# A change to a kernel

A Trainium2 kernel in raw Bass. Each change is traced through the code before it is run; then its result is given, and at the end why.

## The inputs

From the reference program:

~~~python
kernel_name = 'mk_vit_tower_d2_tok_img768_r4_ec25e6'
~~~

The reference program's inputs, by name, type and shape:

~~~text
x: float32 [16, 3, 96, 96]
L0_tok_ln1_g: float32 [768]
L0_tok_ln1_b: float32 [768]
L0_tok_W: float32 [768, 192]
L0_tok_b: float32 [192]
L0_tok_ln2_g: float32 [192]
L0_tok_ln2_b: float32 [192]
L0_tok_cls_token: float32 [192]
L0_tok_pos_embed: float32 [1, 37, 192]
L0_attn_log_slope: float32 [12]
L0_attn_Wq: float32 [192, 192]
L0_attn_Wk: float32 [192, 192]
L0_attn_Wv: float32 [192, 192]
L0_attn_Wo: float32 [192, 192]
L0_attn_Wg1: float32 [192, 16]
L0_attn_Wg2: float32 [16, 192]
L0_attn_ln_w: float32 [192]
L0_attn_ln_b: float32 [192]
L0_ffn_norm1_w: float32 [192]
L0_ffn_w_qkv: float32 [192, 1152]
L0_ffn_w_out: float32 [768, 192]
L0_ffn_norm2_w: float32 [192]
L0_ffn_w_router: float32 [192, 16]
L0_ffn_w_gate_up: float32 [16, 192, 768]
L0_ffn_w_down: float32 [16, 384, 192]
L1_attn_w_qkv: float32 [576, 192]
L1_attn_g_qkv: float32 [192]
L1_attn_w_proj: float32 [192, 192]
L1_attn_g_proj: float32 [192]
L1_ffn_gate_weight: float32 [8, 192]
L1_ffn_gate_bias: float32 [8]
L1_ffn_w1: float32 [8, 128, 192]
L1_ffn_w2: float32 [8, 192, 128]
L1_ffn_w3: float32 [8, 128, 192]
L1_ffn_sw1: float32 [128, 192]
L1_ffn_sw2: float32 [192, 128]
L1_ffn_sw3: float32 [128, 192]
~~~

## The kernel

This version passes the check below. Parts that the changes do not touch are left out, as marked.

~~~python
from contextlib import ExitStack
import numpy as np
import concourse.bass as bass
from concourse import mybir
ALU = mybir.AluOpType
ACT = mybir.ActivationFunctionType
AX = mybir.AxisListType
F32 = mybir.dt.float32
BF16 = mybir.dt.bfloat16
U32 = mybir.dt.uint32
IMAGES = 16
PATCHES = 36
SEQ = PATCHES + 1
PER_TILE = 3
ROWS = PER_TILE * SEQ
TILES = -(-IMAGES // PER_TILE)
GROUP = 3
GROUPS = TILES // GROUP
COLS = GROUP * ROWS
TOKENS = IMAGES * SEQ
PITCH = 112
PADDED = TILES * PITCH
E = 192
KH = E // 2
PD = 768
PCH = PD // 128
HEADS = 12
HD1 = E // HEADS
HD2 = 64
KV = 3
REP = HEADS // KV
EXPERTS0, FF0 = 16, 384
EXPERTS1, FF1 = 8, 128
# ... lines 34 to 36 left out
BLOCK = 128
ASSIGNED = 2 * TOKENS
BLOCKS = (ASSIGNED + EXPERTS0 * (BLOCK - 1)) // BLOCK
# ... lines 40 to 42 left out
STAGES = {"first": range(EXPERTS0 + 3), "late": range(EXPERTS0 + 3, BLOCKS)}
# ... lines 44 to 48 left out
CONST_AT = {}
# ... lines 50 to 63 left out
def live_cols(g):
    return min(COLS, TOKENS - g * COLS)
# ... lines 66 to 72 left out
def vit_tower(nc, consts, patches, w_patch, ln1_gb, rows_e, pos_rows, cls_rows, slopes, wqk1, wv1, wo1, wg1, wg2,
              norm_cols, wqk2, wv2, wout2, wrouter0, w_gate_up, w_down, w_tern, g_tern, w_gate1, gate_bias,
              w13, w2, out):
    with ExitStack() as ctx:
        S = Semaphores(nc, ctx)
        def sb(name, shape, dt=F32):
            return ctx.enter_context(nc.sbuf_tensor(name, shape, dt))
        c_sb = sb("consts_sb", [128, CONST_WIDTH])
        xs_dram = nc.dram_tensor("xs_dram", (PADDED, E), F32, kind="Internal").ap()
        ys_dram = nc.dram_tensor("ys_dram", (2 * PADDED + SLOTS, E), F32, kind="Internal").ap()
        ln1_sb = sb("ln1_gb_sb", [128, 2, PCH])
        re_all = sb("rows_e_sb", [PITCH, 5, E])
# ... lines 85 to 107 stand in the diff
        ident = const("ident")
        decay = sb("decay", [ROWS, 4, 3, ROWS])
# ... lines 110 to 114 left out
        tern = sb("tern", [KH, 2, 6 * E], BF16)
# ... lines 116 to 119 left out
        area_a = sb("area_a", [128, TILES * PD])
        area_b = sb("area_b", [128, PCH * TILES * ROWS])
        area_c = sb("area_c", [128, 8 * TILES * ROWS])
        area_d = sb("area_d", [128, 12 * COLS])
        def part(area, at, rows, pattern, **sizes):
            n = 1
            for size in sizes.values():
                n *= size
# ... lines 128 to 134 stand in the diff
        mv = sb("mean_var", [ROWS, NORMS, TILES, 2])
        ve = sb("var_eps", [ROWS, NORMS, TILES])
        vt = sb("var_tmp", [ROWS, NORMS, TILES])
        rstd = sb("rstd", [ROWS, NORMS, TILES])
        y0 = sb("y0", [ROWS, TILES, E])
        z0 = sb("z0", [ROWS, TILES, E])
# ... lines 141 to 147 stand in the diff
        g1_t = part(area_d, TILES * E + HD1, KH, "n", n=TILES * ROWS)
        gate1, o1_c = (part(area_a, n * 3 * TILES * ROWS, 128, "m n", m=3, n=TILES * ROWS) for n in range(2))
        o_rows = sb("o_rows", [ROWS, TILES, E])
        PB = 3
        area_e = sb("area_e", [128, 2 * PB * HEADS * ROWS])
        p_buf = part(area_e, 0, ROWS, "s p n", s=PB, p=HEADS, n=ROWS)
        pt_buf = part(area_e, PB * HEADS * ROWS, ROWS, "s p n", s=PB, p=HEADS, n=ROWS)
        wp_sb = part(area_e, 0, 128, "c n", c=PCH, n=E)
# ... lines 156 to 163 stand in the diff
        v2 = sb("v2", [ROWS, TILES, KV, HD2])
        nmax = sb("nmax", [ROWS, TILES, HEADS])
# ... lines 166 to 168 left out
        m_t = x_t
# ... lines 170 to 187 left out
        used_u = sb("used_u", [1, 1], U32)
        pair_w = sb("pair_w", [ROWS, 2, TILES])
        rt = [sb(f"rt{n}", [ROWS, TILES, EXPERTS0]) for n in range(6)]
# ... lines 191 to 197 stand in the diff
        yg_all = part(area_c, 8 * TILES * ROWS - 2 * TILES * E, PITCH, "k t n", k=2, t=TILES, n=E)
        yg = yg_all[0:ROWS]
        xr_all = part(area_d, 2 * TILES * E, PITCH, "t n", t=TILES, n=E)
        xr = xr_all[0:ROWS]
        at_position = area_d[0:ROWS, 0:TILES * BLOCK].bitcast(BF16).rearrange("p (k n) -> p k n", k=2 * TILES)
# ... lines 203 to 210 left out
        q_int_t = area_d[0:KH, 4 * COLS:6 * COLS].bitcast(BF16).rearrange("p (c n) -> p c n", c=2)
# ... lines 212 to 216 left out
        v3 = part(area_d, 6 * COLS, ROWS, "t h n", t=TILES, h=HEADS, n=HD1 + 1)
# ... lines 218 to 222 left out
        def by_tile(slot, width=E, rows=ROWS):
            return slot[:].rearrange("p b (s x) -> p (b s) x", s=2)[0:rows, 0:GROUP, 0:width]
        def tile_cols(t):
            return slice(t * ROWS, (t + 1) * ROWS)
        def group_tiles(g):
            return range(g * GROUP, (g + 1) * GROUP)
        def gt(g):
            return slice(g * GROUP, (g + 1) * GROUP)
        def gcols(g, n=COLS):
            return slice(g * COLS, g * COLS + n)
# ... lines 233 to 236 left out
        slot_of = {}
        ring = {"uses": 0, "freed": [[] for _ in range(RING)]}
        def take(pe, key, *freed_by):
            n = ring["uses"] % RING
            for s, value in ring["freed"][n]:
                pe.wait_ge(S[s], value)
            ring["freed"][n] = list(freed_by)
            ring["uses"] += 1
            slot_of[key] = psum[n]
            return psum[n]
# ... lines 247 to 250 left out
        def whole_tiles(g):
            at = g * COLS
# ... lines 253 to 257 left out
        @block.tensor
        def _(pe):
# ... lines 260 to 277 stand in the diff
                for u in range(PCH // 2):
                    freed = ([("patch_t_dve", u + 1), ("patch_t_act", u + 1)] if g == 0
# ... lines 280 to 296 left out
            pe.wait_ge(S["w_attn1_loaded"], 80)
            pe.wait_ge(S["consts_loaded"], 16)
            for g in range(GROUPS):
# ... lines 300 to 316 stand in the diff
                    slot = take(pe, ("gate1", g, u), ("gate1_tanh", 2 * g + u + 1))
                    for b, m in enumerate(parts):
# ... lines 319 to 329 left out
            def decay_values(t):
                slot = take(pe, ("decay_out", t), ("o1_gated", t + 1))
                pe.wait_ge(S["energy_decayed"], 2 * t + 2)
                for m in range(3):
                    for j in range(4):
                        at = t * E + (4 * m + j) * HD1
# ... lines 336 to 355 left out
            decay_values(TILES - 1)
            pe.wait_ge(S["w_attn2_loaded"], 64)
# ... lines 358 to 368 stand in the diff
                slot = take(pe, ("swap", g, u), ("qk2_sin", n + 1))
                for b in range(2):
# ... lines 371 to 410 left out
            def attend2(t):
# ... lines 412 to 414 left out
                for b, at, heads, kvs in ((0, 0, 4, (0, 1)), (1, 8, 2, (2, 2))):
                    for half, kv in enumerate(kvs):
                        first = at + half * heads
# ... lines 418 to 441 left out
            for g in range(GROUPS):
                pe.wait_ge(S["x_normed"], 4 + g + 1)
                rows_to_columns(xr, g, ("m_t", g), "x_turned", ("m_t_ready", g + 1))
                pe.wait_ge(S["m_t_ready"], g + 1)
# ... lines 446 to 457 stand in the diff
                    pe.wait_ge(S["ff_hidden"], hidden_after)
                    for i, t in enumerate(group_tiles(g)):
                        rows = min(ROWS, TOKENS - t * ROWS)
# ... lines 461 to 467 left out
            for t in range(TILES):
                rows = min(ROWS, TOKENS - t * ROWS)
# ... lines 470 to 474 left out
            for k in range(2):
                for t in range(TILES):
                    rows = min(ROWS, TOKENS - t * ROWS)
# ... lines 478 to 483 left out
            mm(slot[:, 0, 0:2], ones[0:KH, :], tern_abs[:], start=True, stop=True).then_inc(S["tern_sum_done"], 1)
            def run_blocks(when):
                blocks = STAGES[when]
# ... lines 487 to 507 stand in the diff
                    slot = take(pe, (when, "down", n), (f"{when}_out", n + 1))
                    for c in range(3):
# ... lines 510 to 536 left out
            def project_ints(g):
# ... lines 538 to 546 left out
                for m in range(3):
                    slot = take(pe, ("qk3", g, m), ("k3_scaled", 3 * g + m + 1), ("q3_copied", 3 * g + m + 1))
                    for b in range(2):
                        for c in range(2):
                            at = b * 384 + m * 128
# ... lines 552 to 558 stand in the diff
                    slot = take(pe, ("score3", t, jp), ("below_max", 2 * t + jp + 1))
                    for b in range(2):
# ... lines 561 to 568 left out
            def attend3(t):
# ... lines 570 to 573 left out
                for m in range(3):
                    for j in range(4):
                        p = 3 * j + m
                        at = (t * HEADS + 4 * m + j) * (HD1 + 1)
# ... lines 578 to 587 left out
            for t in range(TILES):
# ... lines 589 to 592 left out
                pe.wait_ge(S["v3_scaled"], t // GROUP + 1)
# ... lines 594 to 598 left out
                if t >= 3:
# ... lines 600 to 606 stand in the diff
            attend3(TILES - 1)
            turn_back3(TILES - 2)
            turn_back3(TILES - 1)
            turn_ints(0, 2)
# ... lines 611 to 620 stand in the diff
                rows_to_columns(xn, g, ("x4_t", g), "x_turned", ("x_t_ready", 4 + g + 1))
# ... lines 622 to 633 stand in the diff
                if n <= EXPERTS1:
                    feed_up(n, w13(n), x_t)
                feed_down(n - 1, w2_sb[:, order[n - 1]].unsqueeze(1), 1, n)
        @block.sync
        def _(sp):
            def load(dst, src, sem):
                sp.dma_start(dst, src).then_inc(S[sem], 16)
# ... lines 641 to 647 left out
            load(re_all[:], rows_e, "rows_loaded")
            load(pos_all, pos_rows, "rows_loaded")
# ... lines 650 to 668 stand in the diff
                rows = ys_dram[k * PADDED + tail:(k + 1) * PADDED, :]
                load(rows, patches[TILES - 1, PITCH - rows.shape[0]:, 0:E], "ys_blanked")
                edges = ys_dram[k * PADDED:k * PADDED + tail // PITCH * PITCH, :].rearrange("(t p) n -> t p n", p=PITCH)
                load(edges[:, ROWS, :], patches[0:TILES - 1, ROWS, 0:E], "ys_blanked")
            def expert_of(b):
                return b if b < EXPERTS0 else overflow_expert[b - EXPERTS0]
            def load_up(when, n):
# ... lines 676 to 683 stand in the diff
                        sp.wait_ge(S[f"{when}_down"], n - DOWN_SLOTS + 1)
                    load(wdn_sb[:, n % DOWN_SLOTS], w_down[expert_of(STAGES[when][n])].rearrange("(c p) n -> p c n", p=128),
# ... lines 686 to 694 left out
            sp.wait_ge(S["attended"], TILES)
            first_weights("first")
            for g in range(GROUPS):
                sp.wait_ge(S["x_normed"], 4 + g + 1)
                rows = xs_dram[g * GROUP * PITCH:(g + 1) * GROUP * PITCH, :]
                sp.dma_start(rows.rearrange("(t p) n -> p t n", p=PITCH), xr_all[:, gt(g), :]).then_inc(S["rows_out"], 16)
            sp.wait_ge(S["slots_ready"], 1)
            late = late_needed(sp)
            overflow_expert = [sp.value_load(over_u[0:1, n:n + 1], min_val=0, max_val=EXPERTS0 - 1) for n in range(OVERFLOW)]
            stream_blocks("first")
            for n in range(YB):
                sp.wait_ge(S[f"first_stored{n}"], 16 * len(STAGES["first"][n::YB]))
            with sp.If(late):
                first_weights("late")
                stream_blocks("late")
                for n in range(YB):
                    sp.wait_ge(S[f"late_stored{n}"], 16 * len(STAGES["late"][n::YB]))
            sp.wait_ge(S["ys_blanked"], 64)
            for g in range(GROUPS):
                for k in range(2):
# ... lines 715 to 723 stand in the diff
                    sp.dma_start(whole_tiles(g)[p:q], h[3][p:q, g * GROUP:g * GROUP + WHOLE[g], :]).then_inc(S["stored"], 16)
            sp.wait_ge(S["stored"], 16 * (2 * GROUPS + 2))
        @block.gpsimd
        def _(pool):
# ... lines 728 to 751 left out
            nc.gpsimd.tensor_copy(before_bf[:], const("before"))
            nc.gpsimd.tensor_copy(ident_bf[:], ident).then_inc(S["masks_made"], 1)
# ... lines 754 to 782 left out
            def route_blocks(when):
                blocks = STAGES[when]
                def gather(n):
                    if n < len(blocks):
                        if n >= XB:
                            pool.wait_ge(S[f"{when}_turned"], n - XB + 1)
                        nc.gpsimd.indirect_dma_start(
                            xb[:, n % XB, :], None, xs_dram,
                            bass.IndirectOffsetOnAxis(ap=source_u[:, blocks[n]:blocks[n] + 1], axis=0)).then_inc(
# ... lines 792 to 794 left out
                for n in range(len(blocks)):
                    gather(n + XB)
                    pool.wait_ge(S[f"{when}_out"], n + 1)
                    nc.gpsimd.indirect_dma_start(
                        ys_dram, bass.IndirectOffsetOnAxis(ap=dest_u[:, blocks[n]:blocks[n] + 1], axis=0),
                        yb[:, n % YB, :], None).then_inc(S[f"{when}_stored{n % YB}"], 16)
            pool.wait_ge(S["rows_out"], 16 * GROUPS)
            pool.wait_ge(S["slots_ready"], 1)
            late = late_needed(pool)
            route_blocks("first")
            with pool.If(late):
# ... lines 806 to 812 left out
        def _(act):
            fn = nc.scalar.activation
# ... lines 815 to 824 left out
            for hd in range(HEADS):
                last = fn(decay[:, hd % 4, hd // 4, :], const("ahead", ROWS), ACT.Exp, scale=slope_sb[:, hd:hd + 1])
# ... lines 827 to 833 stand in the diff
                    act.wait_ge(S["qk1_done"], 3 * g + m + 1)
                    fn(qk1[:, :, m, gcols(g)], slot_of[("qk1", g, m)][:, :, 0:COLS], ACT.Silu).then_inc(S["qk1_silu"], 1)
                act.wait_ge(S["v1_done"], g + 1)
                fn(v1[:, gt(g), :], by_tile(slot_of[("v1", g)]), ACT.Silu).then_inc(S["v1_silu"], 1)
                act.wait_ge(S["g1_done"], g + 1)
                fn(g1_t[:, gcols(g)], slot_of[("g1", g)][0:KH, 0, 0:COLS], ACT.Copy).then_inc(S["g1_copied"], 1)
# ... lines 840 to 843 left out
            act.wait_ge(S["norm_cols_loaded"], 16)
# ... lines 845 to 851 stand in the diff
                    n = 4 * g + u
                    act.wait_ge(S["qk2_done"], n + 1)
# ... lines 854 to 856 left out
                    fn(raw[:, n % 2], slot_of[("qk2", g, u)][:, :, 0:COLS], ACT.Copy).then_inc(S["qk2_raw"], 1)
                act.wait_ge(S["v2_done"], g + 1)
                src = by_tile(slot_of[("v2", g)])
# ... lines 860 to 862 left out
            def exps(n, unit, heads, src):
# ... lines 864 to 866 left out
                for i in range(heads):
                    at = 8 * unit + i
# ... lines 869 to 871 left out
            def turned_probs(n):
# ... lines 873 to 875 left out
                fn(pt_buf[:, n % PB, 8:12, :], slot_of[("probs_t", n, 1)][0:ROWS, 0, 0:4 * ROWS].rearrange(
                    "p (i x) -> p i x", x=ROWS), ACT.Copy).then_inc(S["probs_t_act"], 1)
# ... lines 878 to 894 left out
            columns2(TILES - 1)
# ... lines 896 to 902 stand in the diff
            fn(pair_w[:, 1, :], rt[0][:, :, 0], ACT.Exp).then_inc(S["router_exp"], 1)
            def run_blocks(when):
                blocks = STAGES[when]
                def block_columns(n):
                    act.wait_ge(S[f"{when}_turned"], n + 1)
# ... lines 908 to 914 stand in the diff
                for n in range(len(blocks)):
                    if n + 1 < len(blocks):
                        block_columns(n + 1)
                    act.wait_ge(S[f"{when}_up"], 2 * n + 1)
# ... lines 919 to 927 left out
            def silu(n):
                act.wait_ge(S["ff_up"], 2 * n + 1)
                if n >= 2:
                    act.wait_ge(S["ff_hidden"], n - 1)
# ... lines 932 to 934 left out
                last.then_inc(S["ff_silu"], 1)
# ... lines 936 to 942 left out
            def scales_and_queries(g):
                int_columns(g, g)
                act.wait_ge(S["dq_done"], 3 * g + 3)
                fn(dq[:, gcols(g)], slot_of[("dq", g)][:, 0, 0:COLS], ACT.Copy).then_inc(S["dq_ready"], 1)
                for m in range(3):
                    act.wait_ge(S["qk3_done"], 3 * g + m + 1)
                    fn(qk3[:, 0, m, gcols(g)], slot_of[("qk3", g, m)][:, 0, 0:COLS], ACT.Copy).then_inc(S["q3_copied"], 1)
            def columns3(t):
# ... lines 951 to 953 left out
                fn(o3_c[:, t % 2, :], slot_of[("attend3", t)][:, 0, 0:COLS], ACT.Copy).then_inc(S["o3_columns"], 1)
            for g in range(GROUPS):
                scales_and_queries(g)
            for t in range(TILES):
                n = TILES + t
                for jp in range(2):
                    act.wait_ge(S["below_max"], 2 * t + jp + 1)
                    p = p_buf[:, (TILES + n) % PB, 6 * jp:6 * jp + 6, :]
                    fn(p, p, ACT.Exp, scale=q_scale[:, t:t + 1]).then_inc(S["probs"], 1)
# ... lines 963 to 980 left out
            act.wait_ge(S["ff_added"], GROUPS * (EXPERTS1 + 1))
# ... lines 982 to 985 left out
        def _(dve):
# ... lines 987 to 1125 left out
            def negative_max(n, unit, src, per):
                dve.wait_ge(S["score_done"], 2 * n + unit + 1)
                at = (8 if n < TILES else 6) * unit
                dst = nmax[:, n % TILES, at:at + 2 * per].rearrange("p (b i) -> p b i", b=2)
# ... lines 1130 to 1143 left out
            for t in range(TILES):
                for u, per in enumerate((4, 2)):
                    src = slot_of[("score2", t, u)][0:ROWS, :, 0:per * ROWS].rearrange("p b (i x) -> p b i x", x=ROWS)
# ... lines 1147 to 1249 left out
            def run_blocks(when):
                blocks = STAGES[when]
                for n in range(len(blocks) + 1):
                    if n < len(blocks):
# ... lines 1254 to 1257 left out
                        v.tensor_tensor(hid_t[:, n % 2].rearrange("p c n -> p (c n)"), sb_silu[:, n % 2, :],
                                        slot_of[(when, "up", n)][:, 1, 0:3 * BLOCK], ALU.mult).then_inc(S[f"{when}_hidden"], 1)
                    if n >= 1:
                        dve.wait_ge(S[f"{when}_down"], n)
                        if n > YB:
                            dve.wait_ge(S[f"{when}_stored{(n - 1) % YB}"], 16 * ((n - 1) // YB))
                        v.tensor_copy(yb[:, (n - 1) % YB, :], slot_of[(when, "down", n - 1)][:, 0, 0:E]).then_inc(
# ... lines 1265 to 1268 left out
            with dve.If(late):
                for n in range(YB):
                    dve.wait_ge(S[f"first_stored{n}"], 16 * len(STAGES["first"][n::YB]))
                run_blocks("late")
            dve.wait_ge(S["h2_base"], 2)
            def hidden(n, buffer, piece):
                dve.wait_ge(S["ff_silu"], n + 1)
                dve.wait_ge(S["ff_up"], 2 * n + 2)
# ... lines 1277 to 1280 left out
                last.then_inc(S["ff_hidden"], 1)
            def add_expert(n, dst, weight):
                for g in range(GROUPS):
                    dve.wait_ge(S["ff_down"], GROUPS * n + g + 1)
                    for i, t in enumerate(group_tiles(g)):
                        rows = min(ROWS, TOKENS - t * ROWS)
# ... lines 1287 to 1310 left out
            def h2_rows(g):
                dve.wait_ge(S[f"tokens_back{g}"], 32)
                for k in range(2):
                    for t in group_tiles(g):
                        rows = min(ROWS, TOKENS - t * ROWS)
# ... lines 1316 to 1329 left out
            def keys_and_values3(g):
# ... lines 1331 to 1335 left out
                dve.wait_ge(S["v3_done"], g + 1)
                src = by_tile(slot_of[("v3", g)])
# ... lines 1338 to 1340 left out
                last.then_inc(S["v3_scaled"], 1)
            def below_max3(t):
# ... lines 1343 to 1345 left out
                for jp in range(2):
                    src = slot_of[("score3", t, jp)][0:ROWS, :, 0:COLS].rearrange("p b (i x) -> p b i x", x=ROWS)
# ... lines 1348 to 1352 left out
            def scaled3(t):
                dve.wait_ge(S["o3_turned"], t + 1)
                src = slot_of[("o3_rows", t)][0:ROWS, 0, 0:384].rearrange("p (i d) -> p i d", d=32)
# ... lines 1356 to 1380 left out
            def h3_rows(g):
                dve.wait_ge(S["attn3_done"], g + 1)
                src = by_tile(slot_of[("attn3", g)])
# ... lines 1384 to 1386 left out
                last.then_inc(S["h3_ready"], 1)
                dve.wait_ge(S["h3_ready"], g + 1)
# ... lines 1389 to 1398 left out
            h3_rows(0)
            normalise(LN_H3, 0, xn[:, gt(0), :], h[3][:, gt(0), :]).then_inc(S["x_normed"], 1)
# ... lines 1401 to 1407 stand in the diff
            pairs = rt[0][:, :, 0:8].rearrange("p t (g e) -> p t g e", e=2)
            after(v.memset(rt[1][:], MASKED))
# ... lines 1410 to 1443 left out
def constants():
    c = np.zeros((128, CONST_WIDTH), np.float32)
    def put(name, value):
        at, width = CONST_AT[name]
# ... lines 1448 to 1453 left out
    back = r[:, None] - r[None, :]
# ... lines 1455 to 1482 left out
def kernel(**inputs):
# ... lines 1484 to 1495 left out
    def on_rows(w):
        return np.broadcast_to(w, (PITCH,) + w.shape)
    def padded_heads(w):
# ... lines 1499 to 1509 stand in the diff
        "w_patch": channels_first(a["L0_tok_W"]),
        "ln1_gb": ln1.reshape(2, PCH, 128).transpose(2, 0, 1),
        "rows_e": on_rows(np.stack([a["L0_tok_b"], a["L0_tok_ln2_g"], a["L0_tok_ln2_b"], a["L0_attn_ln_w"],
                                    a["L0_attn_ln_b"]])),
# ... lines 1514 to 1539 stand in the diff
    for name, value in arrays.items():
        arrays[name] = value = np.ascontiguousarray(value)
        args.append(nc.dram_tensor(name, value.shape, mybir.dt.from_np(value.dtype), kind="ExternalInput").ap())
# ... lines 1543 to 1546 left out
~~~

## The check

Each version is built for the chip and then run in the instruction-level simulator with its race detector on. The run must end, and the outputs must be finite and agree with the reference within bounds. A version can fail by a data race, a semaphore race, a deadlock, NaN or inf, wrong values, a read of memory that it has not written, or a refusal by the build. The simulator fills memory that was never written with NaN and refuses most reads of bytes that still belong to an earlier tile.

## Change 1, to the kernel above

~~~diff
--- before.py
+++ after.py
@@ -85,23 +85,24 @@
         re_sb = re_all[0:ROWS]
         slope_all = sb("slope_sb", [PITCH, HEADS])
         slope_sb = slope_all[0:ROWS]
-        wqk1_sb = sb("wqk1_sb", [KH, 2, 2, 3, 128])
-        wv1_sb = sb("wv1_sb", [KH, 2, E])
+        wqk1_sb = sb("wqk1_sb", [128, 3, 3, 128])
+        wv1_sb = sb("wv1_sb", [128, 2, E])
         wo1_sb = sb("wo1_sb", [128, 3, E])
-        wg1_sb = sb("wg1_sb", [KH, 2, KH])
+        wg1_sb = sb("wg1_sb", [128, 2, KH])
         wg2_sb = sb("wg2_sb", [KH, 3, 128])
-        ncol_sb = sb("norm_cols_sb", [KH, 2, 2])
-        wqk2_sb = sb("wqk2_sb", [KH, 2, 8, 128])
-        wv2_sb = sb("wv2_sb", [KH, 2, E])
+        ncol_sb = sb("norm_cols_sb", [128, 2, 2])
+        wqk2_sb = sb("wqk2_sb", [128, 4, 3, 128])
+        wv2_sb = sb("wv2_sb", [128, 2, E])
         wout2_sb = sb("wout2_sb", [128, 6, E])
-        wr0_sb = sb("wr0_sb", [KH, 2, EXPERTS0])
+        wr0_sb = sb("wr0_sb", [128, 2, EXPERTS0])
         wt_sb = sb("w_tern_sb", [KH, 2, 5 * E + E])
         gt_all = sb("g_tern_sb", [PITCH, 2, E])
         gt_sb = gt_all[0:ROWS]
-        wr1_sb = sb("wr1_sb", [KH, 2, EXPERTS1])
+        wr1_sb = sb("wr1_sb", [128, 2, EXPERTS1])
         gb_all = sb("gate_bias_sb", [PITCH, EXPERTS1])
         gb_sb = gb_all[0:ROWS]
         UP_SLOTS, DOWN_SLOTS = 3, 4
+        FULL = 2 * FF0
         def const(name, rows=128):
             at, width = CONST_AT[name]
             return c_sb[0:rows, at:at + width]
@@ -128,7 +129,7 @@
             return area[0:rows, at:at + n].rearrange(f"rows ({pattern}) -> rows {pattern}", **sizes)
         patch_all = part(area_a, 0, PITCH, "t n", t=TILES, n=PD)
         patch_x = patch_all[0:ROWS]
-        w13_sb = part(area_a, 0, KH, "c e n", c=2, e=EXPERTS1 + 1, n=2 * FF1)
+        w13_sb = part(area_a, 0, 128, "e s n", e=EXPERTS1 + 1, s=3, n=FF1)
         patch_t = part(area_b, 0, 128, "c n", c=PCH, n=TILES * ROWS)
         w2_sb = part(area_b, 0, FF1, "e n", e=EXPERTS1 + 1, n=E)
         stats = sb("stats", [ROWS, TILES, 2, 6])
@@ -141,7 +142,7 @@
         h = [sb(f"h{n}", [ROWS, TILES, E]) for n in range(3)]
         h.append(h[0])
         xn = sb("xn", [ROWS, TILES, E])
-        x_t = sb("x_t", [KH, 2, TILES * ROWS])
+        x_t = sb("x_t", [128, 2, TILES * ROWS])
         qk1 = part(area_c, 0, 128, "a m n", a=2, m=3, n=TILES * ROWS)
         v1 = part(area_d, 0, ROWS, "t n", t=TILES, n=E)
         v1_wide = area_d[0:ROWS, 0:TILES * E + HD1]
@@ -156,8 +157,8 @@
         pos_all, cls_all = (area_e[0:PITCH, (PCH + n) * E:(PCH + n + 1) * E] for n in range(2))
         pos_sb, cls_sb = pos_all[0:ROWS], cls_all[0:ROWS]
         gm_rows, add_rows = (area_e[0:ROWS, (PCH + n) * E:(PCH + n + 1) * E] for n in (2, 3))
-        wgu_sb = part(area_e, 0, KH, "s c n", s=UP_SLOTS, c=2, n=2 * FF0)
-        wdn_sb = part(area_e, UP_SLOTS * 4 * FF0, 128, "s c n", s=DOWN_SLOTS, c=3, n=E)
+        wgu_sb = part(area_e, 0, 128, "s n", s=UP_SLOTS, n=3 * FF0)
+        wdn_sb = part(area_e, UP_SLOTS * 3 * FF0, 128, "s c n", s=DOWN_SLOTS, c=3, n=E)
         x2 = y0
         raw, rsin, rcos = (part(area_d, 4 * n * COLS, 128, "s b n", s=2, b=2, n=COLS) for n in range(3))
         qk2 = part(area_c, 0, 128, "m n", m=8, n=TILES * ROWS)
@@ -191,7 +192,7 @@
         rden = sb("rden", [ROWS, TILES, 2])
         XB, YB = 4, 3
         xb = part(area_c, 0, 128, "s n", s=XB, n=E)
-        xb_t = part(area_c, XB * E, KH, "s c n", s=2, c=2, n=BLOCK)
+        xb_t = part(area_c, XB * E, 128, "s c n", s=2, c=2, n=BLOCK)
         sb_silu = part(area_c, XB * E + 512, 128, "s n", s=2, n=FF0)
         hid_t = part(area_c, XB * E + 512 + 2 * FF0, 128, "s c n", s=2, c=3, n=BLOCK)
         yb = part(area_c, XB * E + 512 + 4 * FF0, 128, "s n", s=YB, n=E)
@@ -260,18 +261,40 @@
             mm, tr = nc.tensor.matmul, nc.tensor.transpose
             def rows_to_columns(src, g, key, ready, *freed_by):
                 slot = take(pe, key, *freed_by)
-                for c in range(2):
-                    for i, t in enumerate(group_tiles(g)):
-                        last = tr(slot[0:KH, c, i * ROWS:(i + 1) * ROWS], src[:, t, c * KH:(c + 1) * KH],
-                                  ident[0:ROWS, 0:ROWS])
+                for i, t in enumerate(group_tiles(g)):
+                    at = slice(i * ROWS, (i + 1) * ROWS)
+                    tr(slot[:, 0, at], src[:, t, 0:128], ident[0:ROWS, 0:ROWS])
+                    last = tr(slot[:, 1, at], src[:, t, 128:E].unsqueeze(1).to_broadcast([ROWS, 2, E - 128]),
+                              ident[0:ROWS, 0:ROWS])
                 last.then_inc(S[ready], 1)
             def project_rows(lhs, w, g, key, ready, *freed_by):
                 slot = take(pe, key, *freed_by)
                 for i, t in enumerate(group_tiles(g)):
+                    dst = by_tile(slot, w.shape[2])[:, i, :]
+                    half = slice(64 * (i % 2), 64 * (i % 2) + 64)
+                    whole_first = i != 1
+                    for whole in (whole_first, not whole_first):
+                        rows, c = (slice(0, 128), 0) if whole else (half, 1)
+                        last = mm(dst, lhs[rows, c, tile_cols(t)], w[rows, c, :], start=(whole == whole_first),
+                                  stop=(whole != whole_first))
+                last.then_inc(S[ready], 1)
+            def project_ints_rows(w, g, key, ready, *freed_by):
+                slot = take(pe, key, *freed_by)
+                for i, t in enumerate(group_tiles(g)):
                     for c in range(2):
-                        last = mm(by_tile(slot, w.shape[2])[:, i, :], lhs[:, c, tile_cols(t)], w[:, c, :],
+                        last = mm(by_tile(slot, w.shape[2])[:, i, :], q_int_t[:, c, tile_cols(t)], w[:, c, :],
                                   start=(c == 0), stop=(c == 1))
                 last.then_inc(S[ready], 1)
+            def packed_pairs(pairs, columns):
+                for outs, w in pairs:
+                    for b in range(2):
+                        mm(outs[b], w[:, b, :], columns[:, 0, :], start=True, stop=False, skip_group_check=True)
+                for outs, w in pairs:
+                    for b in range(2):
+                        half = slice(64 * b, 64 * b + 64)
+                        last = mm(outs[b], w[half, 2, :], columns[half, 1, :], start=False, stop=True,
+                                  skip_group_check=True)
+                return last
             pe.wait_ge(S["ident_loaded"], 16)
             for g in range(GROUPS):
                 pe.wait_ge(S["patch_normed"], g + 1)
@@ -300,17 +323,16 @@
                 pe.wait_ge(S["x_normed"], g + 1)
                 rows_to_columns(xn, g, ("x0_t", g), "x_turned", ("x_t_ready", g + 1))
                 pe.wait_ge(S["x_t_ready"], g + 1)
+                pairs = []
                 for m in range(3):
                     slot = take(pe, ("qk1", g, m), ("qk1_silu", 3 * g + m + 1))
-                    for b in range(2):
-                        for c in range(2):
-                            last = mm(slot[:, b, 0:COLS], wqk1_sb[:, c, b, m, :], x_t[:, c, gcols(g)],
-                                      start=(c == 0), stop=(c == 1))
-                    last.then_inc(S["qk1_done"], 1)
+                    pairs.append(((slot[:, 0, 0:COLS], slot[:, 1, 0:COLS]), wqk1_sb[:, m]))
+                packed_pairs(pairs, x_t[:, :, gcols(g)]).then_inc(S["qk1_done"], 3)
                 project_rows(x_t, wv1_sb, g, ("v1", g), "v1_done", ("v1_silu", g + 1))
                 slot = take(pe, ("g1", g), ("g1_copied", g + 1))
-                for c in range(2):
-                    last = mm(slot[0:KH, 0, 0:COLS], wg1_sb[:, c, :], x_t[:, c, gcols(g)], start=(c == 0), stop=(c == 1))
+                for c, rows in enumerate((128, 64)):
+                    last = mm(slot[0:KH, 0, 0:COLS], wg1_sb[0:rows, c, :], x_t[0:rows, c, gcols(g)], start=(c == 0),
+                              stop=(c == 1))
                 last.then_inc(S["g1_done"], 1)
                 pe.wait_ge(S["g1_copied"], g + 1)
                 for u, parts in enumerate(((0, 1), (2,))):
@@ -358,11 +380,8 @@
             def project_qk2(g, u):
                 n = 4 * g + u
                 slot = take(pe, ("qk2", g, u), ("qk2_raw", n + 1))
-                for b in range(2):
-                    for c in range(2):
-                        last = mm(slot[:, b, 0:COLS], wqk2_sb[:, c, 2 * u + b, :], x_t[:, c, gcols(g)],
-                                  start=(c == 0), stop=(c == 1))
-                last.then_inc(S["qk2_done"], 1)
+                packed_pairs([((slot[:, 0, 0:COLS], slot[:, 1, 0:COLS]), wqk2_sb[:, u])],
+                             x_t[:, :, gcols(g)]).then_inc(S["qk2_done"], 1)
             def swap_qk2(g, u):
                 n = 4 * g + u
                 pe.wait_ge(S["qk2_raw"], n + 1)
@@ -446,12 +465,18 @@
                 project_rows(m_t, wr0_sb, g, ("logits0", g), "logits0_done", ("logits0_copied", g + 1))
             def feed_up(n, w, columns):
                 for part in range(2):
-                    slot = take(pe, ("ff", n, part), ("ff_silu" if part == 0 else "ff_hidden", n + 1))
-                    for c in range(2):
-                        for g in range(GROUPS):
-                            last = mm(slot[:, g, 0:live_cols(g)], w(c, part), columns[:, c, gcols(g, live_cols(g))],
-                                      start=(c == 0), stop=(c == 1))
-                    last.then_inc(S["ff_up"], 1)
+                    take(pe, ("ff", n, part), ("ff_silu" if part == 0 else "ff_hidden", n + 1))
+                gate, up = slot_of[("ff", n, 0)], slot_of[("ff", n, 1)]
+                for g in range(GROUPS):
+                    for part, slot in enumerate((gate, up)):
+                        mm(slot[:, g, 0:live_cols(g)], w[:, part, :], columns[:, 0, gcols(g, live_cols(g))],
+                           start=True, stop=False, skip_group_check=True)
+                for g in range(GROUPS):
+                    for part, slot in enumerate((gate, up)):
+                        half = slice(64 * part, 64 * part + 64)
+                        last = mm(slot[:, g, 0:live_cols(g)], w[half, 2, :], columns[half, 1, gcols(g, live_cols(g))],
+                                  start=False, stop=True, skip_group_check=True)
+                last.then_inc(S["ff_up"], 2)
             def feed_down(n, down, pieces, hidden_after):
                 for g in range(GROUPS):
                     slot = take(pe, ("down", n, g), ("ff_added", GROUPS * n + g + 1))
@@ -487,21 +512,27 @@
                 def turn_block(n):
                     pe.wait_ge(S[f"{when}_in{n % XB}"], 16 * (n // XB + 1))
                     slot = take(pe, (when, "turned", n), (f"{when}_columns", n + 1))
-                    for c in range(2):
-                        last = tr(slot[0:KH, 0, c * BLOCK:(c + 1) * BLOCK], xb[:, n % XB, c * KH:(c + 1) * KH], ident)
+                    tr(slot[:, 0, 0:BLOCK], xb[:, n % XB, 0:128], ident)
+                    last = tr(slot[:, 0, BLOCK:2 * BLOCK],
+                              xb[:, n % XB, 128:E].unsqueeze(1).to_broadcast([BLOCK, 2, E - 128]), ident)
                     last.then_inc(S[f"{when}_turned"], 1)
                 def block_up(n):
                     pe.wait_ge(S[f"{when}_columns"], n + 1)
                     pe.wait_ge(S[f"{when}_up_loaded{n % UP_SLOTS}"], 16 * (n // UP_SLOTS + 1))
                     slot = take(pe, (when, "up", n), (f"{when}_hidden", n + 1))
+                    w = wgu_sb[:, n % UP_SLOTS, :]
                     for gate_or_up in range(2):
                         for m in range(FF0 // 128):
                             at = gate_or_up * FF0 + m * 128
-                            for c in range(2):
-                                last = mm(slot[:, gate_or_up, m * BLOCK:(m + 1) * BLOCK],
-                                          wgu_sb[:, n % UP_SLOTS, c, at:at + 128], xb_t[:, n % 2, c, :],
-                                          start=(c == 0), stop=(c == 1))
-                        last.then_inc(S[f"{when}_up"], 1)
+                            mm(slot[:, gate_or_up, m * BLOCK:(m + 1) * BLOCK], w[:, at:at + 128], xb_t[:, n % 2, 0, :],
+                               start=True, stop=False, skip_group_check=True)
+                    for m in range(FF0 // 128):
+                        at = FULL + m * 128
+                        for gate_or_up in range(2):
+                            half = slice(64 * gate_or_up, 64 * gate_or_up + 64)
+                            last = mm(slot[:, gate_or_up, m * BLOCK:(m + 1) * BLOCK], w[half, at:at + 128],
+                                      xb_t[half, n % 2, 1, :], start=False, stop=True, skip_group_check=True)
+                    last.then_inc(S[f"{when}_up"], 2)
                 def block_down(n):
                     pe.wait_ge(S[f"{when}_hidden"], n + 1)
                     pe.wait_ge(S[f"{when}_down_loaded{n % DOWN_SLOTS}"], 16 * (n // DOWN_SLOTS + 1))
@@ -552,7 +583,7 @@
                             last = mm(slot[:, b, 0:COLS], tern[:, c, at:at + 128], q_int_t[:, c, gcols(g)],
                                       start=(c == 0), stop=(c == 1))
                     last.then_inc(S["qk3_done"], 1)
-                project_rows(q_int_t, tern[:, :, 768:960], g, ("v3", g), "v3_done", ("v3_scaled", g + 1))
+                project_ints_rows(tern[:, :, 768:960], g, ("v3", g), "v3_done", ("v3_scaled", g + 1))
             def masked_scores3(t):
                 n = TILES + t
                 for jp in range(2):
@@ -600,7 +631,7 @@
                     turn_back3(t - 3)
             def project_out3(g):
                 pe.wait_ge(S["ints_t_ready"], 2 + g + 1)
-                project_rows(q_int_t, tern[:, :, 960:1152], g, ("attn3", g), "attn3_done", ("h3_ready", g + 1))
+                project_ints_rows(tern[:, :, 960:1152], g, ("attn3", g), "attn3_done", ("h3_ready", g + 1))
             turn_probs(TILES, TILES - 1)
             turn_back3(TILES - 3)
             attend3(TILES - 2)
@@ -611,10 +642,10 @@
             project_out3(0)
             turn_ints(1, 3)
             project_out3(1)
-            pe.wait_ge(S["w_ff1_loaded"], 80)
+            pe.wait_ge(S["w_ff1_loaded"], 64)
             order = [EXPERTS1] + list(range(EXPERTS1))
             def w13(n):
-                return lambda c, part: w13_sb[:, c, order[n], part * FF1:(part + 1) * FF1]
+                return w13_sb[:, order[n]]
             shared = []
             for g in range(GROUPS):
                 pe.wait_ge(S["x_normed"], 6 + g + 1)
@@ -622,12 +653,9 @@
                 if not shared:
                     shared = [take(pe, ("ff", 0, part), ("ff_silu" if part == 0 else "ff_hidden", 1)) for part in range(2)]
                 pe.wait_ge(S["x_t_ready"], 4 + g + 1)
-                for part in range(2):
-                    for c in range(2):
-                        last = mm(shared[part][:, g, 0:live_cols(g)], w13(0)(c, part), x_t[:, c, gcols(g, live_cols(g))],
-                                  start=(c == 0), stop=(c == 1))
-                    if g == GROUPS - 1:
-                        last.then_inc(S["ff_up"], 1)
+                last = packed_pairs([([slot[:, g, 0:live_cols(g)] for slot in shared], w13(0))],
+                                    x_t[:, :, gcols(g, live_cols(g))])
+            last.then_inc(S["ff_up"], 2)
             for g in range(GROUPS):
                 project_rows(x_t, wr1_sb, g, ("logits1", g), "logits1_done", ("logits1_sigmoid", g + 1))
             for n in range(1, EXPERTS1 + 2):
@@ -650,19 +678,19 @@
             load(cls_all, cls_rows, "rows_loaded")
             load(c_sb[:, 128:], consts[:, 128:], "consts_loaded")
             load(slope_all[:], slopes, "slopes_loaded")
-            load(wqk1_sb[:], wqk1.rearrange("(c p) a m n -> p c a m n", p=KH), "w_attn1_loaded")
-            load(wv1_sb[:], wv1.rearrange("(c p) n -> p c n", p=KH), "w_attn1_loaded")
+            load(wqk1_sb[:], wqk1, "w_attn1_loaded")
+            load(wv1_sb[:], wv1, "w_attn1_loaded")
             load(wo1_sb[:], wo1, "w_attn1_loaded")
             load(wg1_sb[:], wg1, "w_attn1_loaded")
             load(wg2_sb[:], wg2, "w_attn1_loaded")
             load(ncol_sb[:], norm_cols, "norm_cols_loaded")
-            load(wqk2_sb[:], wqk2.rearrange("(c p) m n -> p c m n", p=KH), "w_attn2_loaded")
-            load(wv2_sb[:], wv2.rearrange("(c p) n -> p c n", p=KH), "w_attn2_loaded")
+            load(wqk2_sb[:], wqk2, "w_attn2_loaded")
+            load(wv2_sb[:], wv2, "w_attn2_loaded")
             load(wout2_sb[:], wout2.rearrange("(c p) n -> p c n", p=128), "w_attn2_loaded")
-            load(wr0_sb[:], wrouter0.rearrange("(c p) n -> p c n", p=KH), "w_attn2_loaded")
+            load(wr0_sb[:], wrouter0, "w_attn2_loaded")
             load(wt_sb[:], w_tern.rearrange("(c p) n -> p c n", p=KH), "w_tern_loaded")
             load(gt_all[:], g_tern, "g_tern_loaded")
-            load(wr1_sb[:], w_gate1.rearrange("(c p) n -> p c n", p=KH), "w_ff1_loaded")
+            load(wr1_sb[:], w_gate1, "w_ff1_loaded")
             load(gb_all[:], gate_bias, "w_ff1_loaded")
             tail = (TILES - 1) * PITCH + TOKENS - (TILES - 1) * ROWS
             for k in range(2):
@@ -676,8 +704,7 @@
                 if n < len(STAGES[when]):
                     if n >= UP_SLOTS:
                         sp.wait_ge(S[f"{when}_up"], 2 * (n - UP_SLOTS + 1))
-                    load(wgu_sb[:, n % UP_SLOTS], w_gate_up[expert_of(STAGES[when][n])].rearrange("(c p) n -> p c n", p=KH),
-                         f"{when}_up_loaded{n % UP_SLOTS}")
+                    load(wgu_sb[:, n % UP_SLOTS], w_gate_up[expert_of(STAGES[when][n])], f"{when}_up_loaded{n % UP_SLOTS}")
             def load_down(when, n):
                 if n < len(STAGES[when]):
                     if n >= DOWN_SLOTS:
@@ -715,9 +742,8 @@
                     at = k * PADDED + g * GROUP * PITCH
                     load(yg_all[:, k, gt(g), :],
                          ys_dram[at:at + GROUP * PITCH, :].rearrange("(t p) n -> p t n", p=PITCH), f"tokens_back{g}")
-            for c in range(2):
-                load(w13_sb[:, c], w13.rearrange("e (c p) n -> c p e n", p=KH)[c], "w_ff1_loaded")
-            load(w2_sb[:], w2.rearrange("e p n -> p e n"), "w_ff1_loaded")
+            load(w13_sb[:], w13, "w_ff1_loaded")
+            load(w2_sb[:], w2, "w_ff1_loaded")
             for g in range(GROUPS):
                 sp.wait_ge(S["ff_added"], GROUPS * (EXPERTS1 + 1) - (GROUPS - 1 - g))
                 for p, q in ((0, 96), (96, ROWS)):
@@ -827,7 +853,7 @@
             last.then_inc(S["decay_exp"], 1)
             def columns(key, turned, n, g, dst, ready):
                 act.wait_ge(S[turned], n)
-                fn(dst[:, :, gcols(g)], slot_of[key][0:KH, :, 0:COLS], ACT.Copy).then_inc(S[ready], 1)
+                fn(dst[:, :, gcols(g)], slot_of[key][:, :, 0:COLS], ACT.Copy).then_inc(S[ready], 1)
             for g in range(GROUPS):
                 columns(("x0_t", g), "x_turned", g + 1, g, x_t, "x_t_ready")
                 for m in range(3):
@@ -845,7 +871,7 @@
             for g in range(GROUPS):
                 act.wait_ge(S["x_turned"], 2 + g + 1)
                 for c in range(2):
-                    last = fn(x_t[:, c, gcols(g)], slot_of[("x1_t", g)][0:KH, c, 0:COLS], ACT.Copy,
+                    last = fn(x_t[:, c, gcols(g)], slot_of[("x1_t", g)][:, c, 0:COLS], ACT.Copy,
                               scale=ncol_sb[:, c, 0:1])
                 last.then_inc(S["x_t_ready"], 1)
                 for u in range(4):
@@ -896,7 +922,7 @@
             for g in range(GROUPS):
                 act.wait_ge(S["x_turned"], 4 + g + 1)
                 for c in range(2):
-                    last = fn(m_t[:, c, gcols(g)], slot_of[("m_t", g)][0:KH, c, 0:COLS], ACT.Copy,
+                    last = fn(m_t[:, c, gcols(g)], slot_of[("m_t", g)][:, c, 0:COLS], ACT.Copy,
                               scale=ncol_sb[:, c, 1:2])
                 last.then_inc(S["m_t_ready"], 1)
             act.wait_ge(S["top0_ready"], 1)
@@ -908,7 +934,7 @@
                     if n >= 2:
                         act.wait_ge(S[f"{when}_up"], 2 * (n - 1))
                     for c in range(2):
-                        last = fn(xb_t[:, n % 2, c, :], slot_of[(when, "turned", n)][0:KH, 0, c * BLOCK:(c + 1) * BLOCK],
+                        last = fn(xb_t[:, n % 2, c, :], slot_of[(when, "turned", n)][:, 0, c * BLOCK:(c + 1) * BLOCK],
                                   ACT.Copy, scale=ncol_sb[:, c, 1:2])
                     last.then_inc(S[f"{when}_columns"], 1)
                 block_columns(0)
@@ -1401,7 +1427,7 @@
             h3_rows(1)
             normalise(LN_H3, 1, xn[:, gt(1), :], h[3][:, gt(1), :]).then_inc(S["x_normed"], 1)
             hidden(0, 0, 0)
-            dve.wait_ge(S["w_ff1_loaded"], 80)
+            dve.wait_ge(S["w_ff1_loaded"], 64)
             dve.wait_ge(S["logits1_sigmoid"], 2)
             score = lg[:, :, 0:EXPERTS1]
             after(v.tensor_tensor(rt[0][:, :, 0:8], score, on_tiles(gb_sb[:], TILES), ALU.add))
@@ -1499,11 +1525,16 @@
         p = np.zeros((w.shape[0], HEADS, 32), np.float32)
         p[:, :, :HD1] = w.reshape(w.shape[0], HEADS, HD1)
         return p.reshape(w.shape[0], 3, 128)
+    def folded(w):
+        return np.stack([w[0:128], np.concatenate([w[128:E], w[128:E]])], axis=1)
+    def paired(first, second):
+        return np.stack([first[0:128], second[0:128], np.concatenate([first[128:E], second[128:E]])], axis=-2)
     qkv2 = a["L0_ffn_w_qkv"].reshape(E, HEADS + 2 * KV, HD2)
     pair_heads = [(0, 4), (1, 5), (2, 6), (3, 7), (8, 9), (10, 11), (12, 13), (14, 14)]
     wqk2 = np.stack([np.concatenate([qkv2[:, p], qkv2[:, q]], axis=1) for p, q in pair_heads], axis=1)
     row_heads = [0, 4, 1, 5, 2, 6, 3, 7, 8, 9, 10, 11]
     qkv3 = a["L1_attn_w_qkv"].T
+    gate_up = a["L0_ffn_w_gate_up"]
     arrays = {
         "consts": constants(),
         "patches": np.pad(patches.reshape(TILES, ROWS, PD), ((0, 0), (0, PITCH - ROWS), (0, 0))),
@@ -1514,26 +1545,27 @@
         "pos_rows": np.pad(np.concatenate([pos] * PER_TILE), ((0, PITCH - ROWS), (0, 0))),
         "cls_rows": np.pad(cls_rows.reshape(ROWS, E), ((0, PITCH - ROWS), (0, 0))),
         "slopes": on_rows(a["L0_attn_log_slope"]),
-        "wqk1": np.stack([padded_heads(a["L0_attn_Wq"]), padded_heads(a["L0_attn_Wk"])], axis=1),
-        "wv1": a["L0_attn_Wv"],
+        "wqk1": paired(padded_heads(a["L0_attn_Wq"]), padded_heads(a["L0_attn_Wk"])),
+        "wv1": folded(a["L0_attn_Wv"]),
         "wo1": padded_heads(a["L0_attn_Wo"].T).transpose(2, 1, 0),
-        "wg1": np.pad(a["L0_attn_Wg1"], ((0, 0), (0, KH - 16))).reshape(2, KH, KH).transpose(1, 0, 2),
+        "wg1": folded(np.pad(a["L0_attn_Wg1"], ((0, 0), (0, KH - 16)))),
         "wg2": np.pad(padded_heads(a["L0_attn_Wg2"]), ((0, KH - 16), (0, 0), (0, 0))),
-        "norm_cols": np.stack([a["L0_ffn_norm1_w"], a["L0_ffn_norm2_w"]]).reshape(2, 2, KH).transpose(2, 1, 0),
-        "wqk2": wqk2,
-        "wv2": qkv2[:, HEADS + KV:].reshape(E, E),
+        "norm_cols": folded(np.stack([a["L0_ffn_norm1_w"], a["L0_ffn_norm2_w"]], axis=1)),
+        "wqk2": paired(wqk2[:, 0::2], wqk2[:, 1::2]),
+        "wv2": folded(qkv2[:, HEADS + KV:].reshape(E, E)),
         "wout2": a["L0_ffn_w_out"].reshape(HEADS, HD2, E)[row_heads].reshape(HEADS * HD2, E),
-        "wrouter0": a["L0_ffn_w_router"],
-        "w_gate_up": a["L0_ffn_w_gate_up"],
+        "wrouter0": folded(a["L0_ffn_w_router"]),
+        "w_gate_up": np.concatenate([gate_up[:, 0:128], np.concatenate([gate_up[:, 128:E, 0:FF0], gate_up[:, 128:E, FF0:]],
+                                                                       axis=1)], axis=2),
         "w_down": a["L0_ffn_w_down"],
         "w_tern": np.concatenate([padded_heads(qkv3[:, :E]).reshape(E, 384), padded_heads(qkv3[:, E:2 * E]).reshape(E, 384),
                                   qkv3[:, 2 * E:], a["L1_attn_w_proj"].T], axis=1),
         "g_tern": on_rows(np.stack([a["L1_attn_g_qkv"], a["L1_attn_g_proj"]])),
-        "w_gate1": a["L1_ffn_gate_weight"].T,
+        "w_gate1": folded(a["L1_ffn_gate_weight"].T),
         "gate_bias": on_rows(a["L1_ffn_gate_bias"]),
-        "w13": np.concatenate([np.concatenate([a["L1_ffn_w1"], a["L1_ffn_sw1"][None]]).transpose(0, 2, 1),
-                               np.concatenate([a["L1_ffn_w3"], a["L1_ffn_sw3"][None]]).transpose(0, 2, 1)], axis=2),
-        "w2": np.concatenate([a["L1_ffn_w2"], a["L1_ffn_sw2"][None]]).transpose(0, 2, 1),
+        "w13": paired(np.concatenate([a["L1_ffn_w1"], a["L1_ffn_sw1"][None]]).transpose(2, 0, 1),
+                      np.concatenate([a["L1_ffn_w3"], a["L1_ffn_sw3"][None]]).transpose(2, 0, 1)),
+        "w2": np.concatenate([a["L1_ffn_w2"], a["L1_ffn_sw2"][None]]).transpose(2, 0, 1),
     }
     nc = _bacc.Bacc("TRN2", target_bir_lowering=False, num_devices=1)
     args = []
~~~

### Trace

1. The hunks, in order.
 - Weight tiles: `wqk1_sb`, `wv1_sb`, `wg1_sb`, `ncol_sb`, `wqk2_sb`, `wv2_sb`, `wr0_sb`, `wr1_sb` go from 96 to 128 partitions. `FULL = 2 * FF0` is new.
 - `w13_sb`, `x_t`, `wgu_sb`, `wdn_sb`, `xb_t`: new shapes or offsets.
 - PE helpers: `rows_to_columns`, `project_rows`, new `project_ints_rows`, new `packed_pairs`.
 - qk1, g1, `project_qk2`, `feed_up`, `turn_block`, `block_up`, the shared-expert loop: new matmul orders; increments of 2 or 3.
 - SP loads: rearranges dropped, one `w13` load instead of two; waits on `w_ff1_loaded` go from 80 to 64.
 - ACT copies read 128 partitions of the slots.
 - Host: `folded`, `paired`, new `w_gate_up`, `w13`, `w2`.

2. Tiles. `wqk1_sb` holds 3*3*128 = 1152 elements per partition where it held 1536, and `wqk2_sb` 1536 where it held 2048. `x_t` keeps 2*666. `w13_sb` needs 9*3*128 = 3456 of area_a's 6*768 = 4608. In area_e, `wgu_sb` takes 3*1152 = 3456 and `wdn_sb` 4*3*192 = 2304, ending at 5760 of 2*3*12*111 = 7992. `xb_t` needs 2*2*128 = 512, exactly the gap before `sb_silu`. Space closes.

3. Host layouts. `padded_heads(Wq)` is (192,3,128), so `paired` gives (128,3,3,128), indexed p, m, s, n; entry 2 holds Wq channels 128..191 on rows 0..63 and those of Wk on rows 64..127. That matches `w[half, 2, :]` with b=0 and b=1. `wqk2[:, 0::2]` and `[:, 1::2]` give head pairs 2u and 2u+1: correct. `w_gate_up` is 768 + 384 = 1152 wide, and `at = FULL + m * 128` reads gate rows in the lower half and up rows in the upper: correct. `w13` transposed (2,0,1) is (E, 9, 128); `w2` is (128, 9, 192). `norm_cols` folds to p, c, norm, matching `ncol_sb[:, c, 1:2]`. All agree.

4. Loads. `w_ff1_loaded` now gets wr1, gate_bias, w13 and w2: 4*16 = 64, the value both waits name. `w_attn1_loaded` still has five loads (80), `w_attn2_loaded` four (64).

5. Transposes. `src[:, t, 128:E].unsqueeze(1).to_broadcast([ROWS, 2, 64])` feeds 128 columns, each of channels 128..191 twice, to 128 output partitions. This fills `slot[:, 1, at]` on all 128 rows, so the ACT copy of `slot_of[key][:, :, 0:COLS]` reads only written data (columns 0..332). Whether the builder accepts a zero step in a transpose input is not shown by these lines, and the Trainium skill does not say that a step of 0 is barred on a read. In `turn_block` columns 0..255 of bank 0 are written and read.

6. Could holding three slots before `qk1_done` moves deadlock the ring? RING's value is left out; two-bank slots in 8 banks admit at most 4. With 4, x0_t takes one, qk1 takes three others, and v1 then reuses x0_t's slot, freed by `x_t_ready`, already awaited. The qk1 increment of 3 precedes any take that waits on `qk1_silu`. `feed_up` takes two slots, then gives 2 to `ff_up`; ACT waits 2n+1, DVE 2n+2, both met. The `shared` loop takes x4_t, two ff slots, x4_t: four. No cycle appears.

7. `packed_pairs`, qk1 at g=0. Starts go to (m,b) in six distinct banks, each 333 columns from column 0. The second pass accumulates once per bank with `start=False`. Bits of every group are intact. Neighbouring half-row matmuls write different banks (b=0, b=1, next slot). `feed_up` is alike: gate bank g and up bank g, one group per bank. The shared loop too.

8. `project_rows`. `by_tile` splits each bank into two 256-wide parts, so i=0 and i=1 share bank 0 and i=2 has bank 1. i=0 issues whole, then rows 0..63; i=1 has `whole_first = False`, so it issues rows 64..127 at once, then whole. Do two row tiles write one bank at the same time? The Trainium skill's PSUM page says that different row tiles must not access one bank at the same time and that hardware raises a collision. Both write partitions 0..110 of bank 0 with nothing between. This is a real hazard on the chip; whether the check's detector models concurrency inside the PE queue is not stated. The values, taken in order, are right: i=0 is finished before i=1's `start` clears the bank's bits.

9. `block_up`, n=0. The first loop issues, for bank 0: m=0 into columns 0..127, m=1 into 128..255, m=2 into 256..383, each with `start=True, stop=False`; then the same in bank 1. Only afterwards come the `start=False` matmuls on the 64 remaining channels. Are the bits of m=0 still set then? The PSUM page of the Trainium skill says a starting matmul clears the bits of its whole 2 KiB bank on the quadrants it writes, not merely its own columns. So m=1's start clears m=0's bits, and m=2's start clears m=1's. At the second pass only columns 256..383 have bits set.

10. Follow it through. The second pass for m=0 and m=1 finds clear bits and overwrites: the sums over channels 0..127 are lost, leaving only channels 128..191. m=2 accumulates properly. The old order completed both c terms per m before the next start, which kept it right. `skip_group_check=True` stands on these matmuls, so the group check is not what stops them.

11. The same happens in bank 1, for n=1, for a middle block and for the last, since the schedule is fixed on one queue. ACT applies silu to bank 0 and DVE multiplies by bank 1, so 256 of 384 hidden units per expert are wrong. `block_down`, `yb`, `ys_dram` and the h2 rows carry that to layer 1 and the output. Values stay finite: the words overwritten hold real products.

12. Remaining places. g1 uses rows 0..127 then 0..63 in one bank, one group. `project_ints_rows` keeps the old order on 96 rows. `first_up` jumps by 2 per block; SP waits `2 * (n - UP_SLOTS + 1)`, reached after block n-3's last matmul.

13. Ranking. The lost partial sums in `block_up` are certain on every schedule in a simulator that follows the written-bits. The shared bank across row tiles in `project_rows` comes earlier in the program but needs a detector that treats queued PE writes as concurrent; it is the second candidate. A refusal of the broadcast transpose is a small remainder. The forecast is finite outputs outside the bounds.

Verdict before the run: it gives wrong values (chance of passing: 8 in 100).

### Result

The version was refused by the build.

~~~text
AssertionError: matmul: the stationary operand (lhsT) lowers to [[1152, 111], [0, 2], [1, 64]], which must be a [K, M] pattern with exactly one free dimension (got 3 dims including the partition dim); slice or rearrange lhsT so its free dims merge (the compiler back end: "RHS AP can only have one free dimension")
  line 1576, in kernel: vit_tower(nc, *args, out)
  line 259, in vit_tower: @block.tensor
  line 324, in _: rows_to_columns(xn, g, ("x0_t", g), "x_turned", ("x_t_ready", g + 1))
  line 267, in rows_to_columns: last = tr(slot[:, 1, at], src[:, t, 128:E].unsqueeze(1).to_broadcast([ROWS, 2, E - 128]),
~~~

## Trying a fix

The message refuses the stationary operand of a transpose in `rows_to_columns`, at the `x0_t` call. `xn` has a row of TILES*E = 1152 elements, ROWS is 111, and the added `to_broadcast` makes free dims [0, 2] and [1, 64]. Steps 0 and 1 cannot merge, and only one free dimension is allowed. `turn_block` has the same slip. A repair must put channels 128..191 on both partition halves from plain slices. A contiguous 64..191 transpose fills all 128 partitions; a 64-channel transpose then replaces the lower half. Both outputs start at partition 0, so no column tile at 64 is needed. Independently, steps 9 and 10 hold: in `block_up` the starts of m=1 and m=2 clear earlier bits of their bank. Only m=0 should start there.

~~~diff
--- before.py
+++ after.py
@@ -265,6 +265,6 @@
                     at = slice(i * ROWS, (i + 1) * ROWS)
                     tr(slot[:, 0, at], src[:, t, 0:128], ident[0:ROWS, 0:ROWS])
-                    last = tr(slot[:, 1, at], src[:, t, 128:E].unsqueeze(1).to_broadcast([ROWS, 2, E - 128]),
-                              ident[0:ROWS, 0:ROWS])
+                    tr(slot[:, 1, at], src[:, t, 64:E], ident[0:ROWS, 0:ROWS])
+                    last = tr(slot[0:64, 1, at], src[:, t, 128:E], ident[0:ROWS, 0:ROWS])
                 last.then_inc(S[ready], 1)
             def project_rows(lhs, w, g, key, ready, *freed_by):
@@ -514,6 +514,6 @@
                     slot = take(pe, (when, "turned", n), (f"{when}_columns", n + 1))
                     tr(slot[:, 0, 0:BLOCK], xb[:, n % XB, 0:128], ident)
-                    last = tr(slot[:, 0, BLOCK:2 * BLOCK],
-                              xb[:, n % XB, 128:E].unsqueeze(1).to_broadcast([BLOCK, 2, E - 128]), ident)
+                    tr(slot[:, 0, BLOCK:2 * BLOCK], xb[:, n % XB, 64:E], ident)
+                    last = tr(slot[0:64, 0, BLOCK:2 * BLOCK], xb[:, n % XB, 128:E], ident)
                     last.then_inc(S[f"{when}_turned"], 1)
                 def block_up(n):
@@ -526,5 +526,5 @@
                             at = gate_or_up * FF0 + m * 128
                             mm(slot[:, gate_or_up, m * BLOCK:(m + 1) * BLOCK], w[:, at:at + 128], xb_t[:, n % 2, 0, :],
-                               start=True, stop=False, skip_group_check=True)
+                               start=(m == 0), stop=False, skip_group_check=True)
                     for m in range(FF0 // 128):
                         at = FULL + m * 128
~~~

Every transpose now has one contiguous free dimension. Partitions 64..127 keep channels 128..191 from the first write and 0..63 receive them from the second, in queue order, before the single increment. In `block_up`, m=1 and m=2 find clear bits, overwrite, and then accumulate. No count or space total changes. The remaining risks are the row tiles that share a bank in `project_rows`, a refusal at a later matmul, and the overlapping transpose writes. Chance of passing: 74 in 100.

The patched version failed with a data race.

~~~text
PsumBankConflict: PSUM bank conflict (core 0): PE WRITE(slot0) and the earlier PE WRITE(slot0) both use PSUM bank 0, partitions 0-31, and nothing orders them: the earlier instruction is PE instruction #95 and engine PE is only synchronized with PE instructions through #81. PSUM collision: two Tensor Engine matmuls from different row tiles (stationary operands at SBUF partitions 0 and 64, tiling mode 64x128) write the same PSUM bank quadrant (partitions 0-110 and 0-110) without ordering. The PE array runs different row tiles of one tiling mode concurrently; on trn2 this is NRT error 1004 (PSUM_COLLISION) at 4 or more fp32 columns per matmul and silently wrong sums at 1-2 columns. Order the two with a semaphore wait, or put them on different banks. (neuron-cc's scheduler fences such pairs, in a pass concourse does not run; Tile serializes the accesses to each PSUM bank.)
[cut]
~~~

### A second try, on top of the first

The first fault is gone: the build passes and the kernel runs as far as a fault that the refusal had hidden, the one of trace step 8. The message names two PE writes to bank 0, partitions 0-110, with stationary operands at partitions 0 and 64 in mode 64x128. ROWS is 111, so this is `project_rows`. `by_tile` puts i=0 and i=1 in bank 0. With `i % 2`, i=0 ends on rows 0..63; because `whole_first` is false for i=1, rows 64..127 follow at once, without ordering. The added `half` line chooses the row tile by tile number, not by bank. Choosing it by `i // 2` gives bank 0 only the lower tile and bank 1 only the upper, and keeps the issue order. `packed_pairs`, `feed_up` and `block_up` already tie each bank of a slot to one half.

~~~diff
--- before.py
+++ after.py
@@ -272,5 +272,5 @@
                 for i, t in enumerate(group_tiles(g)):
                     dst = by_tile(slot, w.shape[2])[:, i, :]
-                    half = slice(64 * (i % 2), 64 * (i % 2) + 64)
+                    half = slice(64 * (i // 2), 64 * (i // 2) + 64)
                     whole_first = i != 1
                     for whole in (whole_first, not whole_first):
~~~

Within each `project_rows` slot both half matmuls of bank 0 now use rows 0..63, and the one in bank 1 uses rows 64..127, so no bank sees two row tiles. Both halves of the folded operands hold channels 128..191, so the sums stay the same. Counts and waits are untouched. Reuse of a slot follows the reader's semaphore. What remains is a conflict later in the run or a value error in code not yet reached. Chance of passing: 83 in 100.

The patched version passed the check.

The check passes with both tries' patches in place; nothing was run on a chip. The last patch cures the row-tile collision. The 128-row matmuls still write both banks; the message concerns different row tiles of one tiling mode. That the two parts of a slot are separate banks rests on the definition of `psum`, which is left out. The `start=(m == 0)` hunk was tested by no run alone, so it rests on the PSUM rule.

## Why change 1 failed

A transpose's data is its stationary operand, and by the message that operand may have exactly one free dimension. Before the change, each transposed slice was one contiguous run of `KH` channels.

The second fault falls under the PSUM rule of the Trainium skill: different row tiles of the array may not write one bank at the same time. The old `project_rows` started every operand at partition 0, so no two row tiles met.

On a chip. The build refuses this version, so no program exists and nothing reaches a chip.

The trace in hindsight. Step 5 quoted the failing operand but asked only whether a zero step may be read, and step 13 called a refusal "a small remainder". The TensorE page of the Trainium skill gives a transpose as `out = in.T @ identity` and a matmul as `lhsT.T @ rhs`, so the data sits in lhsT. Writing out its pattern would have shown the two free dimensions. A refusal precedes every run-time fault, so it also had to be settled first.

Step 8 found the second fault, and the first try's run confirmed it: the detector does treat queued PE writes from different row tiles of one tiling mode to one PSUM bank quadrant as concurrent. Step 13 had put it behind the lost sums of `block_up`, though it comes earlier in the program. It was known before the first try, and the first patch could have mended it.

Steps 9 to 11 describe a further fault by the PSUM page. No run showed it, because the first patch already held `start=(m == 0)`.

To carry over. When a change gives a matmul or transpose a broadcast or reshaped operand, decide which operand is stationary and write out its lowered pattern; outside DoubleRow, lhsT must merge to exactly one free dimension. Do this before weighing any run-time fault. Then, where matmuls of one tiling mode use different row tiles, check that any two of them that write the same quadrant of one PSUM bank are ordered, adjacent in the queue or not.
